# A change to a kernel

A Trainium2 kernel in raw Bass. Each change is traced through the code before it is run; then its result is given, and at the end why.

## The inputs

The reference program's inputs, by name, type and shape:

~~~text
x: float32 [6250, 256]
src: int32 [200000]
dst: int32 [200000]
L0_gnn_Wk: float32 [256, 256]
L0_gnn_bk: float32 [256]
L0_gnn_Wq: float32 [256, 256]
L0_gnn_bq: float32 [256]
L0_gnn_Wv: float32 [256, 256]
L0_gnn_bv: float32 [256]
L0_gnn_Wa: float32 [256, 256]
L0_gnn_ba: float32 [256]
L0_gnn_rel_att: float32 [8, 32, 32]
L0_gnn_rel_msg: float32 [8, 32, 32]
L0_gnn_rel_pri: float32 [8]
L0_gnn_skip: float32 []
L0_mix_kln_weight: float32 [8, 1, 32]
L0_mix_kln_bias: float32 [8, 1, 32]
L0_mix_vln_weight: float32 [8, 1, 32]
L0_mix_vln_bias: float32 [8, 1, 32]
L0_ffn_Wg: float32 [256, 8]
L0_ffn_bg: float32 [8]
L0_ffn_W1: float32 [8, 256, 1024]
L0_ffn_b1: float32 [8, 1024]
L0_ffn_W2: float32 [8, 1024, 256]
L0_ffn_b2: float32 [8, 256]
~~~

## The kernel

This version passes the check below. Parts that the changes do not touch are left out, as marked.

~~~python
from contextlib import ExitStack
import concourse.bass as bass
from concourse import mybir
F32 = mybir.dt.float32
I32 = mybir.dt.int32
U32 = mybir.dt.uint32
ALU = mybir.AluOpType
ACT = mybir.ActivationFunctionType
X = mybir.AxisListType.X
P = 128
N = 6250
E = 200000
D = 256
H = 8
DK = D // H
HALVES = D // P
NT = 50
RT = -(-N // P)
NP = NT * P
SLOTS = 8
GROUPS = 8
FAST = SLOTS * GROUPS
UNROLL = 3
BLOCKS = 13
EROWS = BLOCKS * P
SCHED = 512
SKIP = 65536.0
PASSES = -(-RT * GROUPS // UNROLL)
NEG = -1.0e30
LN_EPS = 1e-5
NE = 8
HID = 1024
HC = HID // P
TOK = 2 * P
PJ = 9
ATT = 30
SPL = 12
FFN = 12
def bcast(ap, dims):
    return ap.to_broadcast(dims)
def build(nc, a, out):
    kvd = nc.dram_tensor("kv_table", (NP, 2 * D), F32, kind="Internal").ap()
    xntd = nc.dram_tensor("xn_transposed", (NT, P, D), F32, kind="Internal").ap()
    aggd = nc.dram_tensor("aggregated", (NT, P, D), F32, kind="Internal").ap()
    rpd = nc.dram_tensor("row_pointers", ((NT + 1) * P, 1), I32, kind="Internal").ap()
    schedd = nc.dram_tensor("schedule", (SCHED, 2), I32, kind="Internal").ap()
    with ExitStack() as root:
        root.enter_context(nc.allow_non_contiguous_dma(reason="columns of a few thousand entries, once"))
        def sb(ctx, name, shape, dt=F32):
            return ctx.enter_context(nc.sbuf_tensor(name, shape, dt))
        def pb(ctx, name, shape, dt=F32):
            return ctx.enter_context(nc.psum_tensor(name, shape, dt))
        def sem(name):
            return root.enter_context(nc.semaphore(name))
        ident = sb(root, "ident", [P, P])
        ones = sb(root, "ones", [P, P])
# ... lines 57 to 71 left out
        sched = sb(att, "sched", [1, 2 * SCHED], I32)
        idx_tab = sb(att, "idx_tab", [P, NT * FAST], I32)
        neg_tab = sb(att, "neg_tab", [P, NT * FAST])
# ... lines 75 to 90 left out
        first = sb(pre, "first", [P, BLOCKS], I32)
# ... lines 92 to 107 left out
        fpos_i = sb(pre, "fpos_i", [P, SCHED // P], I32)
        fpos = sb(pre, "fpos", [P, SCHED // P])
# ... lines 110 to 117 left out
        sch_f = sb(pre, "sch_f", [P, SCHED // P, 4])
# ... lines 119 to 154 left out
        acc = sb(att, "acc", [P, NT, D])
        m_tab = sb(att, "m_tab", [P, NT, H])
        z_tab = sb(att, "z_tab", [P, NT, H])
        kv = [sb(att, f"kv{k}", [P, SLOTS, 2 * D]) for k in range(UNROLL)]
        idx = [sb(att, f"idx{k}", [P, SLOTS], I32) for k in range(UNROLL)]
        prod = sb(att, "prod", [P, SLOTS * D])
        ex = [sb(att, f"ex{k}", [P, (SLOTS + 1) * H]) for k in range(UNROLL)]
        hmax = [sb(att, f"hmax{k}", [P, H]) for k in range(UNROLL)]
        mnew = [sb(att, f"mnew{k}", [P, H]) for k in range(UNROLL)]
        zsum = [sb(att, f"zsum{k}", [P, H]) for k in range(UNROLL)]
        o_pos = sb(att, "o_pos", [P, 2])
        o_posi = sb(att, "o_posi", [P, 1], I32)
# ... lines 167 to 169 left out
        att_ps = ExitStack()
        ps_sum = [pb(att_ps, f"ps_sum{k}", [P, 512]) for k in range(UNROLL)]
        att_ps.close()
        att.close()
# ... lines 174 to 200 left out
        ffn_ps = ExitStack()
        ps_h = pb(ffn_ps, "ps_h", [P, 4, 2, TOK])
        ps_y = pb(ffn_ps, "ps_y", [P, 2, 2, D])
        ps_a = pb(ffn_ps, "ps_a", [P, 2, D])
        ps_b = pb(ffn_ps, "ps_b", [P, 512])
        names = """pool_const w_in small_in first_in dve_pre dve_prj dve_att dve_pjl dve_attl dve_spt dve_spl dve_ffl ffn_step dve_step act_pre pe_pre
            block_ready rows_in start_ready start_out end_in window_in sched_ready sched_out sched_in prep_done
            tables_ready pool_step pool_ready
            xnt_ready kvst_ready st_free xnt_out kv_out x2_free x_in0 x_in1 x_free var_ready std_ready xn_ready xt_ps hss_ready hstd_ready
            nh_ready proj_ps gram_ps x_loaded prj_stored gram_done mix_ready
            o_idx o_winin o_kvidx o_gath o_sready o_pready o_vready o_sum att_done agg_out agg_ready left
            w_ffn w_ffns fx_in fagg_in fxn_in agt_ps agt_sb res_ps var2 std2 x3_ready x3_ps x3_sb gate_ps gate_d gate_e gate_n wd_ready wdt_ps wdt_sb
            b2_ps h_ps h_sb y_ps y_used out_ready outd in_free b1_ps ffn_const""".split()
        S = {n: sem(n) for n in names}
        idx_ready = [sem(f"idx_ready{k}") for k in range(UNROLL)]
        kv_free = [sem(f"kv_free{k}") for k in range(UNROLL)]
        gathered = [sem(f"gathered{k}") for k in range(UNROLL)]
        s_ready = [sem(f"s_ready{k}") for k in range(UNROLL)]
        p_ready = [sem(f"p_ready{k}") for k in range(UNROLL)]
        v_ready = [sem(f"v_ready{k}") for k in range(UNROLL)]
        summed = [sem(f"summed{k}") for k in range(UNROLL)]
        def chain(eng, s, i=0, per=0, first=0):
            n = [0]
            def link(ins, carry=False):
                n[0] += 1
                ins.then_inc(s, 1)
                eng.wait_ge(s, i * per + first + n[0])
                if carry:
                    eng.sem_inc(S["dve_step"], 1)
            link.n = n
            return link
        src_rows = a["src"]
        dst_rows = a["dst"]
        block = root.enter_context(nc.Block())
        def gather(pool, dst_ap, table, idx_ap, bound, s):
            pool.indirect_dma_start(out=dst_ap, out_offset=None, in_=table,
                                    in_offset=bass.IndirectOffsetOnAxis(ap=idx_ap, axis=0),
                                    bounds_check=bound, oob_is_err=False).then_inc(s, 16)
        def pool_wait(pool, s, value):
            pool.wait_ge(s, value)
            pool.sem_inc(S["pool_step"], 1)
        @block.sync
        def _(sp):
            sp.dma_start(first[:, :], dst_rows.rearrange("(j q) c -> q j c", q=P)[:, :, 0]).then_inc(S["first_in"], 16)
            for n, w in enumerate(("Wq", "Wk", "Wv", "Wa")):
                sp.dma_start(w_raw[:, n], a["L0_gnn_" + w].rearrange("(c p) n -> p c n", p=P)).then_inc(S["w_in"], 16)
# ... lines 247 to 269 left out
            sp.wait_ge(S["sched_out"], 16)
            sp.dma_start(sched[:, :], schedd.rearrange("(a f) w -> a (f w)", a=1)).then_inc(S["sched_in"], 16)
            sp.wait_ge(S["prep_done"], 1)
            with sp.Fori(0, NT // 2) as i:
                sp.wait_ge(S["x_free"], i + 1)
                for b in range(2):
                    sp.dma_start(xt[:, b, :], a["x"][bass.ds((2 * i + b) * P, P), :]).then_inc(S[f"x_in{b}"], 16)
            sp.wait_ge(S["att_done"], 1)
            sp.dma_start(aggd.rearrange("t p f -> p t f"), acc[:, :, :]).then_inc(S["agg_out"], 16)
            sp.wait_ge(S["agg_out"], 16)
            sp.wait_ge(S["left"], 3)
# ... lines 281 to 288 left out
            sp.sem_inc(S["x2_free"], 1)
            def load(i):
                sp.dma_start(fagg[:, :, :], aggd[bass.ds(2 * i, 2)].rearrange("t p f -> p t f")).then_inc(S["fx_in"], 16)
                sp.dma_start(fxnt[:, :, :, :], xntd[bass.ds(2 * i, 2)].rearrange("t p (c f) -> p t c f", c=HALVES))\
                    .then_inc(S["fx_in"], 16)
                sp.dma_start(fx[:, :, :], a["x"][bass.ds(2 * i * P, TOK), :].rearrange("(t p) f -> p t f", p=P))\
                    .then_inc(S["fx_in"], 16)
            def store(i):
                sp.wait_ge(S["out_ready"], i + 1)
                sp.dma_start(out[bass.ds(2 * i * P, TOK), :].rearrange("(t p) f -> p t f", p=P), x2[:, :, :])\
                    .then_inc(S["outd"], 16)
                sp.wait_ge(S["outd"], 16 * i + 16)
                sp.sem_inc(S["x2_free"], 1)
            load(0)
            with sp.Fori(0, NT // 2 - 1) as i:
# ... lines 304 to 309 left out
        def _(pool):
            g = nc.gpsimd
            g.memset(ident[:, :], 0.0).then_inc(S["pool_const"], 1)
            g.memset(ones[:, :], 1.0).then_inc(S["pool_const"], 1)
            g.memset(rel[:, :, :, :], 0.0).then_inc(S["pool_const"], 1)
            g.iota(node_i[:, :], [[P, NT]], base=0, channel_multiplier=1).then_inc(S["pool_const"], 1)
            g.iota(slot_i[:, :], [[1, FAST]], base=0, channel_multiplier=0).then_inc(S["pool_const"], 1)
            g.iota(fpos_i[:, :], [[P, SCHED // P]], base=0, channel_multiplier=1).then_inc(S["pool_const"], 1)
            g.iota(k3_i[:, :], [[UNROLL, SCHED]], base=0, channel_multiplier=0).then_inc(S["pool_const"], 1)
            g.memset(upto[:, :], 1.0).then_inc(S["pool_const"], 1)
            g.memset(head_mask[:, :], 1.0).then_inc(S["pool_const"], 1)
# ... lines 321 to 336 left out
            for t in range(NT):
                gather(pool, window[:, t, :], src_rows, start_i[:, t:t + 1], E, S["window_in"])
            pool.sem_inc(S["st_free"], 1)
            with pool.Fori(0, NT // 2) as i:
                for b in range(2):
                    pool_wait(pool, S["xnt_ready"], 2 * i + b + 1)
                    pool.dma_start(xntd[bass.ds(2 * i + b, 1)].rearrange("t p f -> p (t f)"),
                                   xnt[:, b].rearrange("p c f -> p (c f)")).then_inc(S["xnt_out"], 16)
                    pool_wait(pool, S["kvst_ready"], 2 * i + b + 1)
                    pool.dma_start(kvd[bass.ds((2 * i + b) * P, P), :], kvst[:, b, :]).then_inc(S["kv_out"], 16)
                pool_wait(pool, S["xnt_out"], 32 * i + 32)
                pool_wait(pool, S["kv_out"], 32 * i + 32)
                pool.sem_inc(S["st_free"], 1)
            pool.wait_ge(S["mix_ready"], 1)
            for k in range(UNROLL):
                g.memset(kv[k][:, :, :], 0.0).then_inc(kv_free[k], 1)
            for s in range(SLOTS):
                g.memset(iota8[:, s:s + 1], float(s)).then_inc(S["pool_ready"], 1)
            pool.wait_ge(S["tables_ready"], 1)
            passes = pool.value_load(counts[0:1, 0:1], min_val=1, max_val=PASSES)
            with pool.Fori(0, passes) as i:
                for k in range(UNROLL):
                    pool_wait(pool, idx_ready[k], i + 1)
                    pool_wait(pool, kv_free[k], i + 1)
                    for s in range(SLOTS):
                        gather(pool, kv[k][:, s, :], kvd, idx[k][:, s:s + 1], N - 1, gathered[k])
            flag = pool.value_load(counts[0:1, 1:2], min_val=0, max_val=1)
            with pool.If(flag > 0):
                with pool.Fori(0, NT) as t:
                    n = pool.value_load(over_n[0:1, bass.ds(t, 1)], min_val=1, max_val=E // SLOTS + 1)
                    n0 = pool.value_load(over_n[0:1, bass.ds(t + NT, 1)], min_val=0, max_val=E // SLOTS + NT)
                    with pool.Fori(0, n) as i:
                        pool_wait(pool, S["o_idx"], n0 + i + 1)
                        gather(pool, o_win[:, :], src_rows, o_posi[:, 0:1], E, S["o_winin"])
                        pool_wait(pool, S["o_kvidx"], n0 + i + 1)
                        for s in range(SLOTS):
                            gather(pool, kv[0][:, s, :], kvd, idx[0][:, s:s + 1], N - 1, S["o_gath"])
            pool.sem_inc(S["left"], 1)
            pool.wait_ge(S["agg_ready"], 1)
            g.iota(topi[:, 0, :], [[1, NE]], base=0, channel_multiplier=0).then_inc(S["ffn_const"], 1)
        @block.tensor
        def _(pe):
            mm = nc.tensor.matmul
            pe.wait_ge(S["dve_pre"], 1)
            for c in range(4):
                w = min(512, EROWS - 512 * c)
                ins = mm(ps_first[:, c, 0:w], ones[:, :], spread[:, 512 * c:512 * c + w], start=True, stop=True)
            ins.then_inc(S["pe_pre"], 1)
            pe.wait_ge(S["w_in"], 64)
            pe.wait_ge(S["small_in"], 16 * 33)
            pe.wait_ge(S["dve_pre"], 2)
            for half in range(HALVES):
                cin = slice(half * P, (half + 1) * P)
                for hc in range(HALVES):
                    for n in range(3):
                        r = qdiag[:, hc] if n == 0 else rel[:, n - 1, hc]
                        ins = mm(ps_w[:, n, half * D + hc * P:half * D + (hc + 1) * P], w_raw[:, n, hc, cin], r,
                                 start=True, stop=True)
            ins.then_inc(S["pe_pre"], 1)
            for half in range(HALVES):
                cin = slice(half * P, (half + 1) * P)
                for hc in range(HALVES):
                    ins = mm(ps_small[:, half * D + hc * P:half * D + (hc + 1) * P], w_raw[:, 3, hc, cin], adiag[:, :],
                             start=True, stop=True)
            ins.then_inc(S["pe_pre"], 1)
            pe.wait_ge(S["dve_pre"], 3)
            for n in range(3):
                for hc in range(HALVES):
                    r = qdiag[:, hc] if n == 0 else rel[:, n - 1, hc]
                    ins = mm(ps_w[:, n, hc * P:(hc + 1) * P], bcast(b_col[:, n, hc:hc + 1], [P, P]), r,
                             start=True, stop=True)
            ins.then_inc(S["pe_pre"], 1)
            pe.wait_ge(S["dve_pre"], 4)
            nc.tensor.transpose(ps_small[0:NT, 0:P], deg_f[:, :], ident[:, :]).then_inc(S["pe_pre"], 1)
            pe.wait_ge(S["dve_pre"], 5)
            mm(ps_small[:, 128:128 + NT], bcast(tng[:, 0:1], [NT, P]), upto[:, :], start=True, stop=True)
            mm(ps_small[:, 192:192 + NT], bcast(tng[:, 0:1], [NT, P]), ident[0:NT, 0:NT], start=True, stop=True)
            mm(ps_small[:, 256:256 + NT], bcast(tng[:, 1:2], [NT, P]), upto[:, :], start=True, stop=True)
            mm(ps_small[:, 320:320 + NT], bcast(tng[:, 1:2], [NT, P]), ident[0:NT, 0:NT], start=True, stop=True)
            mm(ps_small[:, 384:385], bcast(tng[:, 3:4], [NT, P]), ones[0:NT, 0:1], start=True, stop=True)\
                .then_inc(S["pe_pre"], 1)
            pe.wait_ge(S["prep_done"], 1)
            mm(ps_g[:, :], zeros[:, 0:P], zeros[:, :], start=True, stop=False, skip_group_check=True).then_inc(S["gram_ps"], 1)
            with pe.Fori(0, NT // 2) as i:
                for b in range(2):
# ... lines 422 to 425 left out
                for b in range(2):
                    pe.wait_ge(S["xnt_ready"], 2 * i + b + 1)
                    for c in range(HALVES):
                        mm(ps_q[:, b, 0:D], xnt[:, b, c, :], wq[:, c, :], start=(c == 0), stop=(c == HALVES - 1))
                    for c in range(HALVES):
                        ins = mm(ps_kv[:, b, :], xnt[:, b, c, :], wkv[:, c, :], start=(c == 0), stop=(c == HALVES - 1))
                    ins.then_inc(S["proj_ps"], 1)
                for b in range(2):
                    pe.wait_ge(S["nh_ready"], 2 * i + b + 1)
                    for c in range(HALVES):
                        cs = slice(c * P, (c + 1) * P)
                        mm(ps_g[:, cs], nh[:, b, cs], nh[:, b, cs], start=False, stop=False, skip_group_check=True)
                    mm(ps_g[:, D:2 * D], ones[:, :], nh[:, b, :], start=False, stop=False,
                       skip_group_check=True).then_inc(S["gram_ps"], 1)
            pe.wait_ge(S["tables_ready"], 1)
            passes = pe.value_load(counts[0:1, 0:1], min_val=1, max_val=PASSES)
            with pe.Fori(0, passes) as i:
                for k in range(UNROLL):
                    pe.wait_ge(v_ready[k], i + 1)
                    for s in range(SLOTS):
                        ins = mm(ps_sum[k][:, 0:D], ident[:, :], kv[k][:, s, D:2 * D], start=(s == 0), stop=(s == SLOTS - 1))
                    ins.then_inc(summed[k], 1)
                    pe.wait_ge(summed[k], i + 1)
                    pe.sem_inc(kv_free[k], 1)
            flag = pe.value_load(counts[0:1, 1:2], min_val=0, max_val=1)
            with pe.If(flag > 0):
                with pe.Fori(0, NT) as t:
                    n = pe.value_load(over_n[0:1, bass.ds(t, 1)], min_val=1, max_val=E // SLOTS + 1)
                    n0 = pe.value_load(over_n[0:1, bass.ds(t + NT, 1)], min_val=0, max_val=E // SLOTS + NT)
                    with pe.Fori(0, n) as i:
                        pe.wait_ge(S["o_vready"], n0 + i + 1)
                        for s in range(SLOTS):
                            ins = mm(ps_sum[0][:, 0:D], ident[:, :], kv[0][:, s, D:2 * D], start=(s == 0), stop=(s == SLOTS - 1))
                        ins.then_inc(S["o_sum"], 1)
            pe.sem_inc(S["left"], 1)
            pe.wait_ge(S["agg_ready"], 1)
            pe.wait_ge(S["w_ffns"], 64)
            nc.tensor.transpose(ps_b[:, 0:NE * HC], b1r[:, :], ident[0:NE * HC, 0:NE * HC]).then_inc(S["b1_ps"], 1)
            pe.wait_ge(S["w_ffn"], 16 * 2 * NE)
            pe.wait_ge(S["ffn_const"], 2)
            with pe.Fori(0, NT // 2) as i:
# ... lines 467 to 473 left out
                for b in range(2):
                    for c in range(HALVES):
                        mm(ps_a[:, b, :], faggt[:, b, c, :], a_fold[:, c, :], start=(c == 0), stop=False, skip_group_check=True)
                    for c in range(HALVES):
                        ins = mm(ps_a[:, b, c * P:(c + 1) * P], fxnt[:, b, c, :], mix_w[:, c, :], start=False,
                                 stop=(c == 1), skip_group_check=True)
                ins.then_inc(S["res_ps"], 1)
                pe.wait_ge(S["x3_ready"], i + 1)
# ... lines 482 to 486 left out
                for b in range(2):
                    for c in range(HALVES):
                        ins = mm(ps_b[:, 64 + b * NE:64 + (b + 1) * NE], x3t[:, c, b * P:(b + 1) * P], wg[:, c, :],
                                 start=(c == 0), stop=(c == HALVES - 1), skip_group_check=True)
                ins.then_inc(S["gate_ps"], 1)
                def up(e):
                    for q in range(HC // 2):
                        pe.wait_ge(S["h_sb"], 32 * i + 4 * e + q + 1)
                        for j in range(2):
                            c0 = (2 * q + j) * P
                            for c in range(HALVES):
                                ins = mm(ps_h[:, q, j, :], w1[:, e, c, c0:c0 + P], x3t[:, c, :],
                                         start=(c == 0), stop=(c == HALVES - 1), skip_group_check=True)
                        ins.then_inc(S["h_ps"], 1)
                def down(e):
                    pe.wait_ge(S["h_sb"], 32 * i + 4 * (e + 1) + 4)
                    pe.wait_ge(S["y_used"], 8 * i + e + 1)
                    for b in range(2):
                        for c in range(HC):
                            ins = mm(ps_y[:, e % 2, b, :], hid[:, e % 2, c, b * P:(b + 1) * P], w2[:, e, c, :],
                                     start=(c == 0), stop=(c == HC - 1))
                    ins.then_inc(S["y_ps"], 1)
# ... lines 509 to 521 left out
        @block.scalar
        def _(act):
            ac = nc.scalar.activation
            act.wait_ge(S["small_in"], 16 * 33)
# ... lines 526 to 540 left out
            with act.Fori(0, passes) as i:
                for k in range(UNROLL):
                    act.wait_ge(s_ready[k], i + 1)
                    ac(ex[k][:, :], ex[k][:, :], ACT.Exp).then_inc(p_ready[k], 1)
            flag = act.value_load(counts[0:1, 1:2], min_val=0, max_val=1)
            with act.If(flag > 0):
                with act.Fori(0, NT) as t:
                    n = act.value_load(over_n[0:1, bass.ds(t, 1)], min_val=1, max_val=E // SLOTS + 1)
                    n0 = act.value_load(over_n[0:1, bass.ds(t + NT, 1)], min_val=0, max_val=E // SLOTS + NT)
                    with act.Fori(0, n) as i:
                        act.wait_ge(S["o_sready"], n0 + i + 1)
                        ac(ex[0][:, :], ex[0][:, :], ACT.Exp).then_inc(S["o_pready"], 1)
            act.sem_inc(S["left"], 1)
            act.wait_ge(S["agg_ready"], 1)
# ... lines 555 to 579 left out
        def _(dve):
# ... lines 581 to 592 left out
            dve.wait_ge(S["act_pre"], 1)
            link(ts(alpha, alpha, 1.0, None, ALU.add))
            link(v.reciprocal(alpha, alpha))
            link(ts(two_minus_alpha, alpha, -1.0, 2.0, ALU.mult, ALU.add))
            link(ts(aba[:, :], aba[:, :], alpha, None, ALU.mult))
            link(ts(pri[:, :], pri[:, :], float(DK) ** -0.5, None, ALU.mult))
            for hc in range(HALVES):
                ts(qdiag[:, hc, :], ident[:, :], pri[:, hc:hc + 1], None, ALU.mult)
            ts(adiag[:, :], ident[:, :], alpha, None, ALU.mult).then_inc(S["dve_pre"], 1)
            dve.wait_ge(S["pe_pre"], 3)
            v.tensor_copy(wq[:, :, :], ps_w[:, 0, :].rearrange("p (c n) -> p c n", c=HALVES))
# ... lines 604 to 608 left out
            for c in range(4):
                w = min(512, EROWS - 512 * c)
                ins = v.tensor_copy(firsts[:, 512 * c:512 * c + w], ps_first[:, c, 0:w])
            link(ins)
            link(v.tensor_copy(node_f[:, :], node_i[:, :]))
            with dve.Fori(0, NT) as t:
                ts(junk[:, :], firsts[:, :], node_f[:, bass.ds(t, 1)], 0.0, ALU.is_lt, ALU.add,
                   accum_out=coarse[:, bass.ds(t, 1)]).then_inc(S["dve_att"], 1)
                dve.wait_ge(S["dve_att"], t + 1)
            link(ts(block_f[:, :], coarse[:, :], -1.0, 0.0, ALU.add, ALU.max))
            v.tensor_copy(block_i[:, :], block_f[:, :]).then_inc(S["block_ready"], 1)
            dve.wait_ge(S["rows_in"], 16 * NT)
            with dve.Fori(0, NT) as t:
                ts(junk[:, 0:P], rows[:, bass.ds(t, 1), :].rearrange("p a c -> p (a c)"), node_f[:, bass.ds(t, 1)], 0.0,
                   ALU.is_lt, ALU.add, accum_out=fine[:, bass.ds(t, 1)]).then_inc(S["dve_att"], 1)
                dve.wait_ge(S["dve_att"], NT + t + 1)
            link(stt(start_f[:, :], block_f[:, :], float(P), fine[:, :], ALU.mult, ALU.add))
            v.tensor_copy(start_i[:, 0:NT], start_f[:, :]).then_inc(S["start_ready"], 1)
            dve.wait_ge(S["end_in"], 16)
            link(v.tensor_copy(end_f[:, :], end_i[:, :]))
            link(tt(deg_f[:, :], end_f[:, :], start_f[:, :], ALU.subtract))
            ts(valid[:, :], deg_f[:, :], 0.5, None, ALU.is_gt).then_inc(S["dve_pre"], 1)
            dve.wait_ge(S["pe_pre"], 5)
            link(red(tmax[:, :], ps_small[0:NT, 0:P], X, ALU.max))
            link(ts(tint[:, 0:1], tmax[:, :], float(SLOTS - 1), None, ALU.add))
            link(ts(tint[:, 1:2], tint[:, 0:1], 3, None, ALU.logical_shift_right))
            link(v.tensor_copy(tng[:, 2:3], tint[:, 1:2]))
            link(ts(tng[:, 0:1], tng[:, 2:3], 1.0, float(GROUPS), ALU.max, ALU.min))
            link(ts(tng[:, 3:4], tng[:, 2:3], -float(GROUPS), 0.0, ALU.add, ALU.max))
            ts(tng[:, 1:2], tng[:, 3:4], 1.0, None, ALU.max).then_inc(S["dve_pre"], 1)
            dve.wait_ge(S["pe_pre"], 6)
            v.tensor_copy(gend[:, :], ps_small[:, 128:128 + NT])
            v.tensor_copy(grow[:, :], ps_small[:, 192:192 + NT])
            v.tensor_copy(orow[:, 0:NT], ps_small[:, 256:256 + NT])
            link(v.tensor_copy(orow[:, NT:2 * NT], ps_small[:, 320:320 + NT]))
            v.tensor_copy(over_n[:, 0:NT], orow[0:1, NT:2 * NT])
            link(tt(over_n[:, NT:2 * NT], orow[0:1, 0:NT], orow[0:1, NT:2 * NT], ALU.subtract))
            link(v.tensor_copy(fpos[:, :], fpos_i[:, :]))
            for c in range(SCHED // P):
                link(ts(junk[:, 0:RT], gend[:, 0:RT], fpos[:, c:c + 1], 0.0, ALU.is_le, ALU.add,
                        accum_out=sch_f[:, c, 0:1]))
                link(stt(junk[:, 0:RT], gend[:, 0:RT], fpos[:, c:c + 1], grow[:, 0:RT], ALU.is_le, ALU.mult,
                         accum_out=sch_f[:, c, 1:2]))
                link(tt(sch_f[:, c, 2:3], fpos[:, c:c + 1], sch_f[:, c, 1:2], ALU.subtract))
            link(ts(sch_f[:, :, 2], sch_f[:, :, 2], float(GROUPS - 1), None, ALU.min))
            link(stt(sch_f[:, :, 3], sch_f[:, :, 0], float(GROUPS), sch_f[:, :, 2], ALU.mult, ALU.add))
            v.tensor_copy(sch_i[:, :, 0], sch_f[:, :, 0])
            v.tensor_copy(sch_i[:, :, 1], sch_f[:, :, 3]).then_inc(S["sched_ready"], 1)
            link(v.tensor_copy(k3_f[:, :], k3_i[:, :]))
            link(ts(junk[0:1, 0:SCHED], k3_f[:, :], gend[0:1, RT - 1:RT], 0.0, ALU.is_lt, ALU.add, accum_out=cnt_f[:, 0:1]))
            link(ts(cnt_f[:, 1:2], ps_small[0:1, 384:385], 0.5, None, ALU.is_gt))
            link(v.tensor_copy(counts[:, 0:2], cnt_f[:, 0:2]))
            link(v.tensor_copy(slot_f[:, :], slot_i[:, :]))
            neg3 = neg_tab[:, :].rearrange("p (t s) -> p t s", t=NT)
            link(tt(neg3, bcast(slot_f[:, :].unsqueeze(1), [P, NT, FAST]), bcast(deg_f[:, :].unsqueeze(2), [P, NT, FAST]),
                    ALU.is_ge))
            dve.wait_ge(S["window_in"], 16 * NT)
            link(stt(idx_tab[:, :], neg_tab[:, :], SKIP, window[:, :, :].rearrange("p t s -> p (t s)"), ALU.mult, ALU.add))
            link(ts(neg_tab[:, :], neg_tab[:, :], NEG, None, ALU.mult))
            dve.wait_ge(S["sched_in"], 16)
            link(v.memset(zeros[:, :], 0.0))
            dve.sem_inc(S["x_free"], 1)
            dve.sem_inc(S["prep_done"], 1)
            pairs = range(2)
            with dve.Fori(0, NT // 2) as i:
                pl = chain(dve, S["dve_pjl"], i, PJ)
                for b in pairs:
                    dve.wait_ge(S[f"x_in{b}"], 16 * i + 16)
                    ins = v.bn_stats(st6[:, b, :], xt[:, b, :])
                pl(ins, carry=True)
                for b in pairs:
                    v.bn_aggr(mv[:, b, :], st6[:, b, :]).then_inc(S["var_ready"], 1)
# ... lines 681 to 686 left out
                dve.wait_ge(S["xn_ready"], 2 * i + 2)
                dve.sem_inc(S["x_free"], 1)
                xn4 = xn[:, :, :].rearrange("p b (h d) -> p b h d", h=H)
                for b in pairs:
                    ins = red(hsum[:, b, :], xn4[:, b], X, ALU.add)
                pl(ins)
                pl(ts(hsum[:, :, :], hsum[:, :, :], 1.0 / DK, None, ALU.mult))
                for b in pairs:
                    ins = tt(xc[:, b, :].rearrange("p (h d) -> p h d", h=H), xn4[:, b],
# ... lines 696 to 701 left out
                dve.wait_ge(S["hstd_ready"], 2 * i + 2)
                pl(ts(hss[:, :, :], hss[:, :, :], LN_EPS, None, ALU.add))
                pl(v.reciprocal(hr[:, :, :], hss[:, :, :]))
                dve.wait_ge(S["gram_ps"], 2 * i + 1)
# ... lines 706 to 708 left out
                for b in pairs:
                    dve.wait_ge(S["proj_ps"], 2 * i + b + 1)
                    tt(qtab[:, bass.ds(2 * i + b, 1), :].rearrange("p a f -> p (a f)"), ps_q[:, b, 0:D], bias[:, 0:D], ALU.add)
                    dve.wait_ge(S["st_free"], i + 1)
                    tt(kvst[:, b, :], ps_kv[:, b, :], bias[:, D:3 * D], ALU.add).then_inc(S["kvst_ready"], 1)
                assert pl.n[0] == PJ, pl.n[0]
            dve.wait_ge(S["gram_ps"], NT + 1)
            for c in range(HALVES):
# ... lines 717 to 720 left out
                link(tt(mtmp[:, 0, :], ps_g[:, cs], vln_wb[:, cs], ALU.mult))
                link(ts(mtmp[:, 0, :], mtmp[:, 0, :], kln_wc[:, c:c + 1], None, ALU.mult))
                link(stt(mtmp[:, 1, :], vln_bb[:, cs], t_col[:, c:c + 1], mtmp[:, 0, :], ALU.mult, ALU.add))
                link(tt(mtmp[:, 2, :], sums, vln_wb[:, cs], ALU.mult))
                link(stt(mtmp[:, 3, :], vln_bb[:, cs], float(N), mtmp[:, 2, :], ALU.mult, ALU.add))
                link(stt(mtmp[:, 0, :], mtmp[:, 3, :], kln_bc[:, c:c + 1], mtmp[:, 1, :], ALU.mult, ALU.add))
                link(stt(mtmp[:, 1, :], mtmp[:, 0, :], 1.0 / N, head_mask[:, :], ALU.mult, ALU.mult))
                link(stt(mix_w[:, c, :], ident[:, :], two_minus_alpha, mtmp[:, 1, :], ALU.mult, ALU.add))
            dve.wait_ge(S["st_free"], NT // 2 + 1)
            dve.sem_inc(S["mix_ready"], 1)
            v.memset(m_tab[:, :, :], NEG)
            v.memset(z_tab[:, :, :], 0.0)
            v.memset(o_win[:, :], 0)
            link(v.memset(acc[:, :, :], 0.0))
            dve.sem_inc(S["tables_ready"], 1)
            def column(tab, t, w):
                return tab[:, bass.ds(t, 1), :].rearrange("p a f -> p (a f)")
            def stage(k, w, first):
                v.tensor_copy(idx[k][:, :], idx_tab[:, bass.ds(w * SLOTS, SLOTS)]).then_inc(idx_ready[k], 1)
            def scores(ln, k, t, neg, done):
                e3 = ex[k][:, 0:SLOTS * H].rearrange("p (s h) -> p s h", s=SLOTS)
                m = column(m_tab, t, H)
                ln(tt(prod[:, :].rearrange("p (s f) -> p s f", s=SLOTS), kv[k][:, :, 0:D],
                      bcast(qtab[:, bass.ds(t, 1), :], [P, SLOTS, D]), ALU.mult))
                ln(red(ex[k][:, 0:SLOTS * H], prod[:, :].rearrange("p (a d) -> p a d", d=DK), X, ALU.add))
                ln(tt(e3, e3, bcast(neg.unsqueeze(2), [P, SLOTS, H]), ALU.add))
                ln(red(hmax[k][:, :], e3.rearrange("p s h -> p h s"), X, ALU.max))
                ln(tt(mnew[k][:, :], hmax[k][:, :], m, ALU.max))
                tt(ex[k][:, SLOTS * H:], m, mnew[k][:, :], ALU.subtract)
                ln(tt(e3, e3, bcast(mnew[k][:, :].unsqueeze(1), [P, SLOTS, H]), ALU.subtract))
                ts(m, mnew[k][:, :], 1.0, None, ALU.mult).then_inc(done, 1)
            def weigh(ln, k, t, ready, value, done):
                e3 = ex[k][:, 0:SLOTS * H].rearrange("p (s h) -> p s h", s=SLOTS)
                z = column(z_tab, t, H)
                v4 = kv[k][:, :, D:2 * D].rearrange("p s (h d) -> p s h d", h=H)
                dve.wait_ge(ready, value)
                tt(v4, v4, bcast(e3.unsqueeze(3), [P, SLOTS, H, DK]), ALU.mult).then_inc(done, 1)
                red(zsum[k][:, :], e3.rearrange("p s h -> p h s"), X, ALU.add)
                ln(tt(z, z, ex[k][:, SLOTS * H:], ALU.mult))
                ln(tt(z, z, zsum[k][:, :], ALU.add))
            def add_up(ln, k, t, ready, value):
                o = column(acc, t, D)
                o3 = o.rearrange("p (h d) -> p h d", h=H)
                ln(tt(o3, o3, bcast(ex[k][:, SLOTS * H:].unsqueeze(2), [P, H, DK]), ALU.mult))
                dve.wait_ge(ready, value)
                ln(tt(o, o, ps_sum[k][:, 0:D], ALU.add))
            def entry(f):
                t = dve.value_load(sched[0:1, bass.ds(2 * f, 1)], min_val=0, max_val=NT - 1)
                w = dve.value_load(sched[0:1, bass.ds(2 * f + 1, 1)], min_val=0, max_val=NT * GROUPS - 1)
                return t, w
            passes = dve.value_load(counts[0:1, 0:1], min_val=1, max_val=PASSES)
            for k in range(UNROLL):
                w = dve.value_load(sched[0:1, 2 * k + 1:2 * k + 2], min_val=0, max_val=NT * GROUPS - 1)
                stage(k, w, True)
            with dve.Fori(0, passes) as i:
                ln = chain(dve, S["dve_attl"], i, ATT)
                ent = [entry(i * UNROLL + k) for k in range(UNROLL)]
                nxt = [entry(i * UNROLL + UNROLL + k)[1] for k in range(UNROLL)]
                def front(k):
                    t, w = ent[k]
                    dve.wait_ge(gathered[k], 16 * SLOTS * i + 16 * SLOTS)
                    scores(ln, k, t, neg_tab[:, bass.ds(w * SLOTS, SLOTS)], s_ready[k])
                    stage(k, nxt[k], False)
                    dve.wait_ge(s_ready[k], i + 1)
                def back(k):
                    weigh(ln, k, ent[k][0], p_ready[k], i + 1, v_ready[k])
                def total(k):
                    add_up(ln, k, ent[k][0], summed[k], i + 1)
                front(0)
                front(1)
                back(0)
                front(2)
                back(1)
                total(0)
                back(2)
                total(1)
                total(2)
                assert ln.n[0] == ATT, ln.n[0]
            flag = dve.value_load(counts[0:1, 1:2], min_val=0, max_val=1)
            with dve.If(flag > 0):
                with dve.Fori(0, NT) as t:
                    n = dve.value_load(over_n[0:1, bass.ds(t, 1)], min_val=1, max_val=E // SLOTS + 1)
                    n0 = dve.value_load(over_n[0:1, bass.ds(t + NT, 1)], min_val=0, max_val=E // SLOTS + NT)
                    lt = chain(dve, S["dve_spt"], t, 2)
                    lt(ts(o_pos[:, 0:1], start_f[:, bass.ds(t, 1)], float(FAST), None, ALU.add))
                    lt(ts(o_pos[:, 1:2], deg_f[:, bass.ds(t, 1)], -float(FAST), None, ALU.add), carry=True)
                    with dve.Fori(0, n) as i:
                        ln = chain(dve, S["dve_spl"], n0 + i, SPL)
                        v.tensor_copy(o_posi[:, :], o_pos[:, 0:1]).then_inc(S["o_idx"], 1)
                        ln(ts(o_msk[:, 0, :], iota8[:, :], o_pos[:, 1:2], None, ALU.is_ge))
                        ts(o_msk[:, 1, :], o_msk[:, 0, :], NEG, None, ALU.mult)
                        dve.wait_ge(S["o_winin"], 16 * (n0 + i) + 16)
                        stt(idx[0][:, :], o_msk[:, 0, :], SKIP, o_win[:, :], ALU.mult, ALU.add).then_inc(S["o_kvidx"], 1)
                        ts(o_pos[:, 0:1], o_pos[:, 0:1], float(SLOTS), None, ALU.add)
                        ln(ts(o_pos[:, 1:2], o_pos[:, 1:2], -float(SLOTS), None, ALU.add))
                        dve.wait_ge(S["o_gath"], 16 * SLOTS * (n0 + i) + 16 * SLOTS)
                        scores(ln, 0, t, o_msk[:, 1, :], S["o_sready"])
                        weigh(ln, 0, t, S["o_pready"], n0 + i + 1, S["o_vready"])
                        add_up(ln, 0, t, S["o_sum"], n0 + i + 1)
                        assert ln.n[0] == SPL, ln.n[0]
            link(ts(z_tab[:, :, :], z_tab[:, :, :], 0.5, None, ALU.max))
            link(v.reciprocal(z_tab[:, :, :], z_tab[:, :, :]))
            link(tt(z_tab[:, :, :], z_tab[:, :, :], bcast(valid[:, :].unsqueeze(2), [P, NT, H]), ALU.mult))
            acc4 = acc[:, :, :].rearrange("p t (h d) -> p (t h) d", h=H)
            link(tt(acc4, acc4, bcast(z_tab[:, :, :].rearrange("p t h -> p (t h)").unsqueeze(2), [P, NT * H, DK]), ALU.mult))
            dve.sem_inc(S["att_done"], 1)
            dve.wait_ge(S["agg_ready"], 1)
            dve.wait_ge(S["ffn_const"], 2)
            dve.wait_ge(S["w_ffns"], 64)
            link(v.tensor_copy(iotae[:, :], topi[:, 0, :]))
            dve.sem_inc(S["y_used"], 2)
            dve.sem_inc(S["ffn_step"], 1)
            with dve.Fori(0, NT // 2) as i:
                ln = chain(dve, S["dve_ffl"], i, FFN)
# ... lines 835 to 837 left out
                ln(tt(x2[:, :, :], ps_a[:, :, :], fx[:, :, :], ALU.add))
                dve.sem_inc(S["in_free"], 1)
                ln(tt(x2[:, :, :], x2[:, :, :], bcast(aba[:, :].unsqueeze(1), [P, 2, D]), ALU.add))
                for b in pairs:
                    ins = v.bn_stats(fst[:, b, :], x2[:, b, :])
                ln(ins, carry=True)
                v.bn_aggr(fmv[:, 0, :], fst[:, 0, :])
                v.bn_aggr(fmv[:, 1, :], fst[:, 1, :]).then_inc(S["var2"], 1)
# ... lines 846 to 851 left out
                ln(tt(lg[:, :, :], ps_b[:, 64:64 + 2 * NE].rearrange("p (b e) -> p b e", b=2),
                      bcast(bgb[:, :].unsqueeze(1), [P, 2, NE]), ALU.add), carry=True)
                for b in pairs:
                    ins = v.max(top[:, b, :], lg[:, b, :])
# ... lines 856 to 882 left out
def kernel(**inputs):
# ... lines 884 to 895 left out
    dram = {k: nc.dram_tensor(k, v.shape, mybir.dt.from_np(v.dtype), kind="ExternalInput").ap() for k, v in arrays.items()}
    out = nc.dram_tensor("out", (NP, D), F32, kind="ExternalOutput").ap()
# ... lines 898 to 901 left out
~~~

## The check

Each version is built for the chip and then run in the instruction-level simulator with its race detector on. The run must end, and the outputs must be finite and agree with the reference within bounds. A version can fail by a data race, a semaphore race, a deadlock, NaN or inf, wrong values, a read of memory that it has not written, or a refusal by the build. The simulator fills memory that was never written with NaN and refuses most reads of bytes that still belong to an earlier tile.

## Change 1, to the kernel above

~~~diff
--- before.py
+++ after.py
@@ -213,7 +213,6 @@
             b2_ps h_ps h_sb y_ps y_used out_ready outd in_free b1_ps ffn_const""".split()
         S = {n: sem(n) for n in names}
         idx_ready = [sem(f"idx_ready{k}") for k in range(UNROLL)]
-        kv_free = [sem(f"kv_free{k}") for k in range(UNROLL)]
         gathered = [sem(f"gathered{k}") for k in range(UNROLL)]
         s_ready = [sem(f"s_ready{k}") for k in range(UNROLL)]
         p_ready = [sem(f"p_ready{k}") for k in range(UNROLL)]
@@ -349,15 +348,16 @@
                 pool.sem_inc(S["st_free"], 1)
             pool.wait_ge(S["mix_ready"], 1)
             for k in range(UNROLL):
-                g.memset(kv[k][:, :, :], 0.0).then_inc(kv_free[k], 1)
+                g.memset(kv[k][:, :, :], 0.0).then_inc(S["pool_ready"], 1)
             for s in range(SLOTS):
                 g.memset(iota8[:, s:s + 1], float(s)).then_inc(S["pool_ready"], 1)
+            pool.wait_ge(S["pool_ready"], UNROLL + SLOTS)
             pool.wait_ge(S["tables_ready"], 1)
             passes = pool.value_load(counts[0:1, 0:1], min_val=1, max_val=PASSES)
             with pool.Fori(0, passes) as i:
                 for k in range(UNROLL):
                     pool_wait(pool, idx_ready[k], i + 1)
-                    pool_wait(pool, kv_free[k], i + 1)
+                    pool_wait(pool, summed[k], i + 1)
                     for s in range(SLOTS):
                         gather(pool, kv[k][:, s, :], kvd, idx[k][:, s:s + 1], N - 1, gathered[k])
             flag = pool.value_load(counts[0:1, 1:2], min_val=0, max_val=1)
@@ -438,6 +438,8 @@
                     mm(ps_g[:, D:2 * D], ones[:, :], nh[:, b, :], start=False, stop=False,
                        skip_group_check=True).then_inc(S["gram_ps"], 1)
             pe.wait_ge(S["tables_ready"], 1)
+            for k in range(UNROLL):
+                mm(ps_sum[k][:, 0:D], ones[:, :], acc[:, 0, :], start=True, stop=True).then_inc(summed[k], 1)
             passes = pe.value_load(counts[0:1, 0:1], min_val=1, max_val=PASSES)
             with pe.Fori(0, passes) as i:
                 for k in range(UNROLL):
@@ -445,8 +447,6 @@
                     for s in range(SLOTS):
                         ins = mm(ps_sum[k][:, 0:D], ident[:, :], kv[k][:, s, D:2 * D], start=(s == 0), stop=(s == SLOTS - 1))
                     ins.then_inc(summed[k], 1)
-                    pe.wait_ge(summed[k], i + 1)
-                    pe.sem_inc(kv_free[k], 1)
             flag = pe.value_load(counts[0:1, 1:2], min_val=0, max_val=1)
             with pe.If(flag > 0):
                 with pe.Fori(0, NT) as t:
@@ -643,14 +643,14 @@
             link(v.tensor_copy(orow[:, NT:2 * NT], ps_small[:, 320:320 + NT]))
             v.tensor_copy(over_n[:, 0:NT], orow[0:1, NT:2 * NT])
             link(tt(over_n[:, NT:2 * NT], orow[0:1, 0:NT], orow[0:1, NT:2 * NT], ALU.subtract))
-            link(v.tensor_copy(fpos[:, :], fpos_i[:, :]))
+            link(ts(fpos[:, :], fpos_i[:, :], -1.0, None, ALU.add))
             for c in range(SCHED // P):
                 link(ts(junk[:, 0:RT], gend[:, 0:RT], fpos[:, c:c + 1], 0.0, ALU.is_le, ALU.add,
                         accum_out=sch_f[:, c, 0:1]))
                 link(stt(junk[:, 0:RT], gend[:, 0:RT], fpos[:, c:c + 1], grow[:, 0:RT], ALU.is_le, ALU.mult,
                          accum_out=sch_f[:, c, 1:2]))
                 link(tt(sch_f[:, c, 2:3], fpos[:, c:c + 1], sch_f[:, c, 1:2], ALU.subtract))
-            link(ts(sch_f[:, :, 2], sch_f[:, :, 2], float(GROUPS - 1), None, ALU.min))
+            link(ts(sch_f[:, :, 2], sch_f[:, :, 2], float(GROUPS - 1), 0.0, ALU.min, ALU.max))
             link(stt(sch_f[:, :, 3], sch_f[:, :, 0], float(GROUPS), sch_f[:, :, 2], ALU.mult, ALU.add))
             v.tensor_copy(sch_i[:, :, 0], sch_f[:, :, 0])
             v.tensor_copy(sch_i[:, :, 1], sch_f[:, :, 3]).then_inc(S["sched_ready"], 1)
@@ -735,7 +735,7 @@
             dve.sem_inc(S["tables_ready"], 1)
             def column(tab, t, w):
                 return tab[:, bass.ds(t, 1), :].rearrange("p a f -> p (a f)")
-            def stage(k, w, first):
+            def stage(k, w):
                 v.tensor_copy(idx[k][:, :], idx_tab[:, bass.ds(w * SLOTS, SLOTS)]).then_inc(idx_ready[k], 1)
             def scores(ln, k, t, neg, done):
                 e3 = ex[k][:, 0:SLOTS * H].rearrange("p (s h) -> p s h", s=SLOTS)
@@ -764,40 +764,31 @@
                 ln(tt(o3, o3, bcast(ex[k][:, SLOTS * H:].unsqueeze(2), [P, H, DK]), ALU.mult))
                 dve.wait_ge(ready, value)
                 ln(tt(o, o, ps_sum[k][:, 0:D], ALU.add))
-            def entry(f):
-                t = dve.value_load(sched[0:1, bass.ds(2 * f, 1)], min_val=0, max_val=NT - 1)
-                w = dve.value_load(sched[0:1, bass.ds(2 * f + 1, 1)], min_val=0, max_val=NT * GROUPS - 1)
-                return t, w
+            def tile_of(f):
+                return dve.value_load(sched[0:1, bass.ds(2 * f + 2, 1)], min_val=0, max_val=NT - 1)
+            def place_of(f):
+                return dve.value_load(sched[0:1, bass.ds(2 * f + 3, 1)], min_val=0, max_val=NT * GROUPS - 1)
             passes = dve.value_load(counts[0:1, 0:1], min_val=1, max_val=PASSES)
             for k in range(UNROLL):
-                w = dve.value_load(sched[0:1, 2 * k + 1:2 * k + 2], min_val=0, max_val=NT * GROUPS - 1)
-                stage(k, w, True)
+                stage(k, dve.value_load(sched[0:1, 2 * k + 3:2 * k + 4], min_val=0, max_val=NT * GROUPS - 1))
+            link(v.memset(ex[UNROLL - 1][:, :], 0.0))
             with dve.Fori(0, passes) as i:
                 ln = chain(dve, S["dve_attl"], i, ATT)
-                ent = [entry(i * UNROLL + k) for k in range(UNROLL)]
-                nxt = [entry(i * UNROLL + UNROLL + k)[1] for k in range(UNROLL)]
-                def front(k):
-                    t, w = ent[k]
+                tile = [dve.value_load(sched[0:1, bass.ds(2 * UNROLL * i + 2 * k, 1)], min_val=0, max_val=NT - 1)
+                        for k in range(UNROLL + 1)]
+                place = [place_of(i * UNROLL + k) for k in range(2 * UNROLL)]
+                for k in range(UNROLL):
                     dve.wait_ge(gathered[k], 16 * SLOTS * i + 16 * SLOTS)
-                    scores(ln, k, t, neg_tab[:, bass.ds(w * SLOTS, SLOTS)], s_ready[k])
-                    stage(k, nxt[k], False)
+                    scores(ln, k, tile[k + 1], neg_tab[:, bass.ds(place[k] * SLOTS, SLOTS)], s_ready[k])
+                    stage(k, place[UNROLL + k])
+                    add_up(ln, (k - 1) % UNROLL, tile[k], summed[(k - 1) % UNROLL], i + (1 if k == 0 else 2))
                     dve.wait_ge(s_ready[k], i + 1)
-                def back(k):
-                    weigh(ln, k, ent[k][0], p_ready[k], i + 1, v_ready[k])
-                def total(k):
-                    add_up(ln, k, ent[k][0], summed[k], i + 1)
-                front(0)
-                front(1)
-                back(0)
-                front(2)
-                back(1)
-                total(0)
-                back(2)
-                total(1)
-                total(2)
+                    weigh(ln, k, tile[k + 1], p_ready[k], i + 1, v_ready[k])
                 assert ln.n[0] == ATT, ln.n[0]
+            add_up(link, UNROLL - 1, tile_of(passes * UNROLL - 1), summed[UNROLL - 1], passes + 1)
             flag = dve.value_load(counts[0:1, 1:2], min_val=0, max_val=1)
             with dve.If(flag > 0):
+                dve.wait_ge(S["pool_ready"], UNROLL + SLOTS)
                 with dve.Fori(0, NT) as t:
                     n = dve.value_load(over_n[0:1, bass.ds(t, 1)], min_val=1, max_val=E // SLOTS + 1)
                     n0 = dve.value_load(over_n[0:1, bass.ds(t + NT, 1)], min_val=0, max_val=E // SLOTS + NT)
~~~

### Trace

1. Hunks in order.
- The `kv_free` semaphores go.
- Pool: the `kv[k]` memsets now raise `pool_ready`. A wait for `UNROLL + SLOTS` = 11 is added. The gathers wait on `summed[k]` instead of `kv_free[k]`.
- PE, prologue: three matmuls of `ones` by `acc[:, 0, :]` into `ps_sum[k][:, 0:D]`, each raising `summed[k]`.
- PE, loop: the wait on `summed[k]` and the `kv_free` increment go.
- DVE, schedule: `fpos` is shifted by -1, and column 2 is clamped at 0.
- DVE, `stage`: one argument is dropped.
- DVE, loop: entries are read one place later. `add_up` of slot k-1 sits between `scores(k)` and `weigh(k)`. `ex[2]` is zeroed before the loop, and one `add_up` follows it.
- DVE, overflow: a wait on `pool_ready` is added.

2. Schedule. Entry f now describes position f-1. Entry 0 has `fpos` = -1, so no `gend` is <= -1. Column 0 is 0, column 1 is 0, and column 2 is -1, then `min` 7, `max` 0 gives 0. Tile 0 and place 0 result, both within `min_val=0`. The count of passes uses `k3_f`, not `fpos`, so it does not move. RT = 49, so there are at most 392 positions and PASSES = 131. The farthest entry in the loop is f = 3*130 + 5 = 395, column 2*395 + 3 = 793, below 1024. Past the end, column 0 is at most 49 and the place at most 49*8 + 7 = 399, which meets the stated limit.

3. Tiles. At pass i, `tile[k]` reads column 6i + 2k, entry 3i + k, position 3i + k - 1. `tile[k + 1]` is therefore the position of slot k, and `tile[0]` is slot 2 of the pass before. `place_of(3i + k)` reads entry 3i + k + 1, position 3i + k. The final `tile_of(passes * UNROLL - 1)` reads entry 3*passes, position 3*passes - 1, the last slot 2. The pairing of tiles and sums is right.

4. Chain count. `scores` has six `ln` calls, `weigh` two, `add_up` two: ten per slot, thirty in all, equal to ATT = 30. The assert holds.

5. Semaphore values. The prologue brings each `summed[k]` to 1, and pass i brings it to i + 2. Pool at pass 0 asks for 1, at pass 1 for 2, at pass 130 for 131, so each gather follows the previous sum of that slot. DVE at k = 0 asks `summed[2]` for i + 1 (pass i-1's sum, or the prologue). At k = 1 and 2 it asks `summed[0]` and `summed[1]` for i + 2. The last call asks for passes + 1. No cycle appears: the sum of slot 0 needs `v_ready[0]`, raised in `weigh(0)` before `add_up(0)` is reached.

6. Could the gathers overtake the memsets of `kv[k]`? `pool.wait_ge(S["pool_ready"], UNROLL + SLOTS)` waits for three plus eight completions, all of them. A printed wait for fewer does not exist; lines left out cannot be judged.

7. Is `ps_sum[k]` overwritten before DVE reads it? For k = 0, pass i's sum is read at k = 1 of pass i, and the next matmul needs `v_ready[0]` of pass i + 1. For k = 2, the read is at k = 0 of the next pass, and `weigh(2)` comes later. Each read is linked with a wait, so the bank is free by then. The prologue matmuls write these banks after `tables_ready`, which follows the linked reads of `ps_g`.

8. Is `ex[k]`'s last column block still good in `add_up`? `scores` for slot k comes after the `add_up` of that slot each time. At pass 0, `ex[2]` was zeroed by `link(v.memset(ex[UNROLL - 1][:, :], 0.0))`, and ACT touches it only after `s_ready[2]`. That access closes.

9. Source of the prologue matmuls. `acc[:, 0, :]` was written by `link(v.memset(acc[:, :, :], 0.0))` before `sem_inc(S["tables_ready"], 1)`, and PE waits for that. The read is of initialised zeros, and `ones` is a Pool constant already used on PE. But who writes `acc[:, 0, :]` next?

10. At i = 0, k = 0, DVE runs `add_up(ln, 2, tile[0], summed[2], 1)`. With `tile[0]` = 0 from step 2, its first instruction is `ln(tt(o3, o3, bcast(ex[k][:, SLOTS * H:]...` and it writes `acc[:, 0, :]`. The `dve.wait_ge(ready, value)` on `summed[2]` stands after that write, so it does not protect it.

11. What has DVE waited on by then? `tables_ready` is its own increment. `gathered[0]` >= 128 comes from eight gathers that Pool issued after `summed[0]` >= 1, so the prologue matmul of k = 0 is complete. The other two raise `summed[1]` and `summed[2]`. Pool waits for those only after issuing slot 0's gathers, and the gathers of slot 0 do not depend on them. The waits inside `scores` are DVE's own links. No `p_ready` (an ACT signal) and no `summed` signal of PE is waited for before the write.

12. Does PE queue order help? The Trainium skill's TensorE page says matmuls start and complete in program order. That puts k = 1 and k = 2 after k = 0, so completion of the first says nothing of the later reads. The engines are unsynchronised otherwise. The reads of `acc[:, 0, :]` by the second and third prologue matmuls are unordered against DVE's write in `add_up`. A gather takes far longer than two matmuls, so the values would normally be unharmed: the product is zero either way. The pair still has no ordering edge, and it occurs on every input because entry 0 always gives tile 0.

13. Remaining places. In the overflow path, `kv[0]`, `idx[0]`, `ex[0]` and `ps_sum[0]` are reused after the last `add_up(0)` waited for `summed[0]`, and `o_idx` follows. The removed PE wait also guarded `left`; `att_done` follows DVE's waits on all three last sums, so the storage reuse after it is covered. `iota8` is covered by the new DVE wait on `pool_ready`.

14. Weighing. The schedule shift, counts, sum order and reuse of `kv` come out right, with no deadlock. The one open place is DVE's first write of `acc[:, 0, :]` against the PE prologue reads for slots 1 and 2, ordered by nothing printed. A happens-before detector is expected to report it in the first pass; if it judged by elapsed time only, the version would likely pass.

Verdict before the run: it fails with a data race (chance of passing: 21 in 100).

### Result

The version failed with a data race.

~~~text
RaceCondition: Single-core race (core 0)
WRITE(acc) without proper synchronization with prior op READ(acc) which is PE instruction #486, but this WRITE is only synchronized with PE instructions through #484.
Prior Instruction I-872 :  PE Matmult out=[dt.float32@ps_sum2_set:[[512, 128], [1, 256]]] in=[dt.float32@acc_set:[[12800, 128], [1, 256]], dt.float32@ones_set:[[128, 128], [1, 128]]] start_tensor_calc=True stop_tensor_calc=True tile_size=(128, 128) tile_position=(0, 0)  update:S[summed2]++1
Current Instruction I-2398 : DVE TensorTensor out=[dt.float32@acc_set:R[DVE_tmp_2403][[12800, 128], [1, 256]]] in=[dt.float32@acc_set:R[DVE_tmp_2403][[12800, 128], [1, 256]], dt.float32@ex2_set+64:[[72, 128], [1, 8], [0, 32]]] op=AluOpType.mult  update:S[dve_attl]++1
~~~

## Trying a fix

Steps 10 to 12 found it: `add_up`'s first multiply is DVE I-2398, writing `acc`; the unordered read, PE #486 (I-872), is the third prologue matmul, raising `summed2`. DVE is synchronized only through #484, the first. DVE needs `summed[2]` at 1 before the loop; queue order covers #485.

~~~diff
--- before.py
+++ after.py
@@ -773,4 +773,5 @@
                 stage(k, dve.value_load(sched[0:1, 2 * k + 3:2 * k + 4], min_val=0, max_val=NT * GROUPS - 1))
             link(v.memset(ex[UNROLL - 1][:, :], 0.0))
+            dve.wait_ge(summed[UNROLL - 1], 1)
             with dve.Fori(0, passes) as i:
                 ln = chain(dve, S["dve_attl"], i, ATT)
~~~

The third prologue matmul's completion covers all three reads of `acc`, because matmuls complete in order. No deadlock arises: those matmuls need only `tables_ready`, raised before the wait. The next increment of `summed[2]` follows `v_ready[2]`, hence follows this wait, so no semaphore race is added. Chain counts and storage stay unchanged. The remaining risk is a later race that the first report hid, chiefly around left-out storage or the overflow path. Chance of passing: 86 in 100.

The patched version passed the check.

The run bears out the forecast: the race is gone, and no later one that it hid was reported; the patched version was not run on a chip. The patch cures the fault with one wait and gives up only DVE's freedom to enter the loop before the prologue matmuls end. A Pool wait for `summed[2]` at 1 before its loop is an untested alternative. In the forecast, "need only `tables_ready`" is too narrow: PE must first pass its earlier waits, such as `nh_ready`; DVE had passed `gram_ps` at NT + 1.

## Why change 1 failed

The rule, from the message, is that a write must be ordered after an earlier read of the same bytes. A wait that stands after the write cannot supply that order.

Before the change no printed PE instruction read `acc`, so the wait inside `add_up` had no PE read of `acc` to guard, and it could stand after the multiply.

By the code a chip would keep its values: `acc` holds zeros and `ex[2]` was zeroed, so the unordered write puts zero over zero. The later add already followed the wait.

The trace in hindsight. The trace's verdict was right, and steps 10 and 11 decided it. Step 2 calls 395 the farthest entry, but 395 is the argument of `place_of`; column 793 lies in entry 396, still inside the table. Recounted: 6 + 2 + 2 links per slot, 30 in all, equal to ATT; farthest column 2*395 + 3 = 793; `summed[k]` at i + 2 after pass i. Step 14's open doubt, whether the detector goes by ordering edges or by elapsed time, is settled: it reported the pair although step 12 expects a gather to take far longer than the two matmuls, and its message speaks of synchronization, not of time. The message names slot 2's read; that slot 1's read is also unordered follows from the code. Step 6 leaves unprinted lines unjudged, and the patched version's pass supports its closing in the simulator.

To carry over. When a prologue matmul is added to prime a semaphore, treat its operands as real reads, and check that the first later write to those bytes stands after a wait that covers the last such matmul, even if only zeros are involved.
